# A change to a kernel

A Trainium2 kernel in raw Bass. Each change is traced through the code before it is run; then its result is given, and at the end why.

## The inputs

From the reference program:

~~~python
kernel_name = 'mk_decoder_preln_d2_seqx_r4_8cc0c0'
~~~

The reference program's inputs, by name, type and shape:

~~~text
x: float32 [8, 512, 256]
ctx_1024: float32 [8, 1024, 256]
L0_attn_A: float32 [64, 64]
L0_attn_dt_A: float32 []
L0_attn_B_w: float32 [64, 256]
L0_attn_B_b: float32 [64]
L0_attn_C_w: float32 [64, 256]
L0_attn_C_b: float32 [64]
L0_attn_D_w: float32 [256, 64]
L0_attn_D_b: float32 [256]
L0_attn_conv_w: float32 [256, 1, 3]
L0_attn_conv_b: float32 [256]
L0_attn_gate_w: float32 [512, 256]
L0_attn_gate_b: float32 [512]
L0_attn_ln_in_g: float32 [256]
L0_attn_ln_in_b: float32 [256]
L0_attn_ln_st_g: float32 [64]
L0_attn_ln_st_b: float32 [64]
L0_xattn_wq: float32 [256, 256]
L0_xattn_bq: float32 [256]
L0_xattn_wk: float32 [256, 256]
L0_xattn_bk: float32 [256]
L0_xattn_wv: float32 [256, 256]
L0_xattn_bv: float32 [256]
L0_xattn_wo: float32 [256, 256]
L0_xattn_bo: float32 [256]
L0_ffn_qweights: int32 [6, 256, 256]
L0_ffn_scales: float32 [6, 256, 16]
L0_ffn_biases: float32 [6, 256]
L0_ffn_lora_a: float32 [6, 32, 256]
L0_ffn_lora_b: float32 [6, 256, 32]
L0_ffn_ln_gamma: float32 [3, 256]
L0_ffn_ln_beta: float32 [3, 256]
L1_attn_qkv_w: float32 [768, 256]
L1_attn_qkv_b: float32 [768]
L1_attn_fc_w: float32 [256, 256]
L1_attn_fc_b: float32 [256]
L1_xattn_g1: float32 [256]
L1_xattn_b1: float32 [256]
L1_xattn_g2: float32 [256]
L1_xattn_b2: float32 [256]
L1_xattn_Wq: float32 [256, 1024]
L1_xattn_Wkv: float32 [256, 2048]
L1_xattn_Wout: float32 [1024, 256]
L1_ffn_w_gate: float32 [1024, 256]
L1_ffn_w_up: float32 [1024, 256]
L1_ffn_w_down: float32 [256, 1024]
~~~

## The kernel

This version passes the check below. Parts that the changes do not touch are left out, as marked.

~~~python
from contextlib import ExitStack
import concourse.bass as bass
from concourse import mybir
F32 = mybir.dt.float32
F32R = mybir.dt.float32r
BF16 = mybir.dt.bfloat16
I32 = mybir.dt.int32
ALU = mybir.AluOpType
ACT = mybir.ActivationFunctionType
AX = mybir.AxisListType
P = 128
B, T, D = 8, 512, 256
TC = 1024
NT = T // P
KD = D // P
S = 64
# ... lines 17 to 21 left out
HEADS = 16
DH = 16
GROUPS = 4
GH = HEADS // GROUPS
QPART = [0, 1, 0]
KPART = [0, 0, 1]
SLOTS = len(QPART)
STACK = SLOTS * DH
PARTS = max(QPART) + 1
XH = 16
XD = 64
# ... lines 33 to 37 left out
class Pools:
    def __init__(self, nc, ctx, tag):
        self.nc, self.ctx, self.tag = nc, ctx, tag
    def sb(self, name, shape, dt=F32):
        return self.ctx.enter_context(self.nc.sbuf_tensor(f"{self.tag}_{name}", shape, dt))
    def ps(self, name, shape, dt=F32):
        return self.ctx.enter_context(self.nc.psum_tensor(f"{self.tag}_{name}", shape, dt))
def sems(nc, ctx, tag, names):
    made = [nc.alloc_semaphore(f"{tag}_{n}") for n in names.split()]
    ctx.extend(made)
    return made
class NormBuffers:
    def __init__(self, nc, ctx, semctx, tag, tiles=NT):
        pool = Pools(nc, ctx, tag + "_ln")
        self.tiles = tiles
        self.stats = pool.sb("stats", [P, tiles, 6])
        self.mv = pool.sb("mv", [P, tiles, 2])
        self.turn = pool.sb("turn", [P, 1])
        self.var_eps = pool.sb("var_eps", [P, tiles])
        self.rstd = pool.sb("rstd", [P, tiles])
        (self.stats_done, self.mv_done, self.eps_added, self.rstd_done, self.normed) = sems(
            nc, semctx, tag + "_ln", "stats_done mv_done eps_added rstd_done normed")
# ... lines 60 to 93 left out
        for par in range(2):
            batch(2 * it + par, par, it, True)
    for par in range(2):
# ... lines 97 to 100 left out
class ContextWeights:
    def __init__(self, nc, ctx):
        pool_ = Pools(nc, ctx, "cw")
        self.xk = pool_.sb("xk", [P, 2, KD, XH * XD], F32R)
        self.xv = pool_.sb("xv", [P, 2, KD, XH * XD], F32R)
        self.kv0 = pool_.sb("kv0", [P, 2, 2, KD, D], F32R)
# ... lines 107 to 127 left out
def ssm_inputs(nc, io, g, semctx):
    with ExitStack() as ctx:
        pool_ = Pools(nc, ctx, "si")
# ... lines 131 to 159 left out
        first = NormBuffers(nc, ctx, semctx, "si1")
        second = NormBuffers(nc, ctx, semctx, "si2")
# ... lines 162 to 189 left out
        with nc.Block() as block:
            @block.sync
            def _(sp):
# ... lines 193 to 202 left out
                def load_weights(i):
                    if i:
                        sp.wait_ge(w_low_done, 2 * i)
                    if i < 4:
                        sp.dma_start(w_raw[:, :], io[("xwk", "xwv")[i // 2]][:, i % 2, :]).then_inc(w_raw_loaded, 16)
                    else:
                        for a, name in enumerate(("wk0", "wv0")):
                            sp.dma_start(w_raw[:, a * KD * D:(a + 1) * KD * D],
                                         io[name].rearrange("p k n -> p (k n)")).then_inc(w_raw_loaded, 16)
# ... lines 212 to 638 left out
JOBS, JOB_SLOTS, JOB_BANKS, PER_STEP = len(JOB_ORDER), 6, 6, 3
STEPS_PER_JOB = JOB_SLOTS // PER_STEP
K_RING, V_RING = 3, 4
# ... lines 642 to 646 left out
def scan(nc, io, g, semctx):
    with ExitStack() as ctx:
        pool_ = Pools(nc, ctx, "sc")
# ... lines 650 to 666 left out
        k_low = pool_.sb("k_low", [P, K_RING, T])
# ... lines 668 to 676 left out
        STORES = PARTS * KD
        cleared, u_ready, uT_ready, v_ready, sum_ready, sigma_ready, r_ready = sems(
# ... lines 679 to 682 left out
        with nc.Block() as block:
# ... lines 684 to 754 left out
            def _(pe):
                products = [(k, w_part, n_part) for w_part, n_part in ((0, 0), (1, 0), (0, 1)) for k in range(KD)]
                def product(n, j, i):
                    bank = (JOBS * n + j) % JOB_BANKS
# ... lines 759 to 873 left out
            def _(dve):
                dve.memset(hist[:, :, :, :], 0.0).then_inc(cleared, 1)
                dve.memset(eps[:, :], EPS).then_inc(cleared, 1)
                dve.memset(r[:, :], 1.0).then_inc(cleared, 1)
                dve.memset(u_t[:, :], 0.0).then_inc(cleared, 1)
                dve.wait_ge(cleared, 4)
# ... lines 880 to 900 left out
class ContextValues:
    def __init__(self, nc, ctx, semctx, tag, io, chunks):
        pool = Pools(nc, ctx, tag + "_cv")
        self.io, self.chunks = io, chunks
        self.parts = pool.sb("parts", [P, 2, 2, KD, T], F32R)
        self.kept_v = pool.sb("kept_v", [P, NT, T])
        self.banks = pool.ps("banks", [P, NT, T])
        self.ready, self.kept = sems(nc, semctx, tag + "_cv", "ready kept")
        self.loaded = sems(nc, semctx, tag + "_cv", "loaded_even loaded_odd")
        self.stored = sems(nc, semctx, tag + "_cv", " ".join(f"stored_{t}" for t in range(NT)))
    def load(self, sp, i):
# ... lines 912 to 914 left out
        for part, src in enumerate((self.io["norm_t"], self.io["ctx_low"])):
            sp.dma_start(self.parts[:, i % 2, part, :, :].bitcast(F32),
                         src[n // 2][:, :, n % 2 * T:(n % 2 + 1) * T]).then_inc(self.loaded[i % 2], 16)
# ... lines 918 to 940 left out
def ssm_outputs(nc, io, g, semctx):
    Y_STEPS = NT + 2
    with ExitStack() as ctx:
        pool_ = Pools(nc, ctx, "so")
# ... lines 945 to 955 left out
        q_low = pool_.sb("q_low", [P, KD, XH * XD], F32R)
        yt_ps = pool_.ps("yt_ps", [P, T])
        o_ps = pool_.ps("o_ps", [P, NT, D])
        cleared, w_loaded, sq_done, ms_done, eps_done, rs_done, y_step, yT_ready, yT_done, o_ready, o_added, o_gated = sems(
            nc, semctx, "so", "cleared w_loaded sq_done ms_done eps_done rs_done y_step yT_ready yT_done o_ready o_added o_gated")
        q_loaded, q_high_done, q_low_done, parts_stored = sems(nc, semctx, "so", "q_loaded q_high_done q_low_done parts_stored")
        values = ContextValues(nc, ctx, semctx, "so", io, range(B))
        w = g.context
        x_done = sems(nc, semctx, "so", "x_even x_odd")
        u_loaded = sems(nc, semctx, "so", " ".join(f"u_{n}" for n in range(B // 2)))
        with nc.Block() as block:
            @block.sync
            def _(sp):
                sp.wait_ge(cleared, 2)
                sp.dma_start(d_w[0:S, :], io["D_w"]).then_inc(w_loaded, 16)
                sp.dma_start(vec64[:, :, :], io["vec64"].partition_broadcast(P)).then_inc(w_loaded, 16)
# ... lines 972 to 986 left out
                for part, src in enumerate((q_high, q_low)):
                    for k in range(KD):
                        sp.dma_start(io["w_parts"][:, :, 0, part, k, :].rearrange("u p n -> p u n"),
                                     src[:, k, :].bitcast(F32).rearrange("p (u n) -> p u n", u=XPAIRS)).then_inc(parts_stored, 16)
                values.wait(sp)
                sp.wait_ge(parts_stored, 16 * 2 * KD)
            @block.tensor
            def _(pe):
                pe.wait_ge(w_loaded, 32)
# ... lines 996 to 1031 left out
                def add(b, par, it, has_next):
                    if b + 2 < B:
                        inverse_norms(b + 2)
                    pool.wait_ge(o_gated, b + 1)
                    xb = g.x[:, bass.ds(b * NT, NT), :]
                    pool.tensor_tensor(xb, xb, o[:, par, :, :], ALU.add).then_inc(x_done[par], 1)
                    if 1 <= b <= KD:
                        pool.wait_ge(q_high_done, 1)
                        pool.tensor_tensor(q_low[:, b - 1, :], q_raw[:, b - 1, :], q_high[:, b - 1, :].bitcast(F32),
                                           ALU.subtract).then_inc(q_low_done, 1)
# ... lines 1042 to 1045 left out
            def _(dve):
                dve.memset(d_w[:, :], 0.0).then_inc(cleared, 1)
                dve.memset(y[:, :, :], 0.0).then_inc(cleared, 1)
                dve.wait_ge(cleared, 2)
                dve.wait_ge(w_loaded, 32)
                dve.tensor_scalar(vec64[:, 2, :], vec64[:, 2, :], S ** 0.5, None, ALU.mult).then_inc(cleared, 1)
                dve.wait_ge(cleared, 3)
# ... lines 1053 to 1058 left out
                def times_c(b, par):
# ... lines 1060 to 1066 left out
                    dve.tensor_tensor(ys, ys, vec64[:, 3, :].unsqueeze(1).broadcast_to([P, NT, S]), ALU.add).then_inc(y_step, 1)
                    dve.wait_ge(y_step, Y_STEPS * b + NT + 1)
                    dve.tensor_tensor(ys, ys, g.c[:, bass.ds(b * NT, NT), :], ALU.mult).then_inc(y_step, 1)
                def batch(b, par, it, has_next):
# ... lines 1071 to 1074 left out
                    dve.tensor_tensor(o[:, par, :, :], o_ps[:, :, :],
                                      g.row("D_b").unsqueeze(1).broadcast_to([P, NT, D]), ALU.add).then_inc(o_added, 1)
                    if b + 2 < B:
                        normed_state(b + 2, par, it + 1)
                    dve.wait_ge(o_added, b + 1)
                    dve.tensor_tensor(o[:, par, :, :], o[:, par, :, :], g.gate[:, bass.ds(b * NT, NT), :],
                                      ALU.mult).then_inc(o_gated, 1)
                normed_state(0, 0, 0)
# ... lines 1083 to 1089 stand in the diff
        pool_ = Pools(nc, ctx, tag)
        w = [pool_.sb(f"w{i}", [P, KD, D]) for i in range(len(names))]
        if own_keys:
            w_hi = [pool_.sb(f"w_hi{i}", [P, KD, D], F32R) for i in range(len(names))]
# ... lines 1094 to 1099 left out
        qparts = pool_.sb("qparts", [P, 2, PARTS, KD, T], F32R)
        kparts = pool_.sb("kparts", [P, 2, PARTS, KD, T], F32R)
        v1 = pool_.sb("v1", [P, GROUPS, KT, GH, 32])
        norm = NormBuffers(nc, ctx, semctx, tag)
        tp = pool_.ps("tp", [P, KD, T])
        q_ps = pool_.ps("q_ps", [P, KD, T])
# ... lines 1106 to 1117 stand in the diff
        with nc.Block() as block:
            @block.sync
# ... lines 1120 to 1125 stand in the diff
                    if own_keys:
                        store_parts(sp, io[kstack], b, ((k_high, KD * (b + 1)), (k_low, KD * (b + 1))), kparts[:, par, :, :, :], k_stored[par])
# ... lines 1128 to 1139 stand in the diff
                    pe.wait_ge(norm.normed, NT * b + NT)
                    if b:
                        pe.wait_ge(x_high, KD * b)
                        if own_keys:
# ... lines 1144 to 1148 left out
                def project(b, i, ps, ready, low):
                    par = b % 2
                    for m in range(KD):
                        cols = slice(m * P, (m + 1) * P)
                        if b:
                            pe.wait_ge(low, KD * (b - 1) + m + 1)
                        for c in range(KD):
                            if own_keys:
# ... lines 1157 to 1162 left out
                def values(b):
                    par = b % 2
                    for r in range(VR):
                        if b:
                            pe.wait_ge(v_done, KT * (b - 1) + 2 * r + 2)
                        for i in range(2):
                            rows = slice((2 * r + i) * P, (2 * r + i + 1) * P)
# ... lines 1170 to 1176 left out
                for b in range(B):
# ... lines 1178 to 1184 left out
                    elif b == 0:
                        pe.wait_ge(w_loaded[Q], 16)
# ... lines 1187 to 1193 left out
            def _(act):
                def keep_turned(b):
# ... lines 1196 to 1201 left out
                    for c in range(KD):
                        act.activation((x_hi if own_keys else xT)[:, par, c, :], tp[:, c, :], ACT.Copy).then_inc(x_high, 1)
                def high_parts(b, full, ready, bias, parts, high, stored):
                    par = b % 2
                    act.wait_ge(stored[par], 16 * STORES * (b // 2))
                    for m in range(KD):
                        act.wait_ge(ready, KD * b + m + 1)
                        act.activation(parts[:, par, 0, m, :], full[:, m, :], ACT.Identity, bias=g.col(bias, m)).then_inc(high, 1)
                def keep_values(b):
                    act.wait_ge(ones_set, 1)
                    act.wait_ge(v_stored, 16 * b)
                    for r in range(VR):
                        act.wait_ge(v_ready, VR * b + r + 1)
                        for i in range(2):
                            act.activation(v1[:, :, 2 * r + i, :, 0:DH],
                                           v_ps[:, r, i, :].rearrange("p (g h d) -> p g h d", g=GROUPS, h=GH),
                                           ACT.Copy).then_inc(v_done, 1)
                if own_keys:
                    for i in range(len(names)):
                        act.wait_ge(w_loaded[i], 16)
                        act.activation(w_hi[i][:, :, :], w[i][:, :, :], ACT.Copy).then_inc(w_high, 1)
                keep_turned(0)
                for b in range(B):
                    if b + 1 < B:
                        keep_turned(b + 1)
                    high_parts(b, q_ps, q_ready, bq, qparts, q_high, q_stored)
                    if own_keys:
                        high_parts(b, k_ps, k_ready, bk, kparts, k_high, k_stored)
                        keep_values(b)
            @block.gpsimd
            def _(pool):
# ... lines 1233 to 1238 stand in the diff
                norm.on_gpsimd(pool, 1, g)
                if own_keys:
                    weight_low(K)
                    weight_low(V)
                    pool.memset(v1[:, :, :, :, :], 1.0).then_inc(ones_set, 1)
# ... lines 1244 to 1246 left out
            def _(dve):
                def moments(b):
                    norm.moments(dve, b, lambda j: g.x[:, b * NT + j, :])
                def apply(b):
                    dve.wait_ge(xT_ready, b)
                    if own_keys and b:
# ... lines 1253 to 1277 left out
                for b in range(B):
                    if own_keys and b + 1 < B:
# ... lines 1280 to 1283 left out
                    low_parts(b, q_ps, bq, qparts, q_high, q_low)
                    if b + 3 < B:
                        moments(b + 3)
                    if own_keys:
                        low_parts(b, k_ps, bk, kparts, k_high, k_low)
class Turns:
    def __init__(self, banks):
        self.banks, self.order, self.at = banks, [], {}
    def add(self, kind, n):
        self.at[kind, n] = len(self.order)
        self.order.append((kind, n))
    def bank(self, kind, n):
        return self.at[kind, n] % self.banks
# ... lines 1297 to 1303 stand in the diff
    assert MP == 2 * KT
    UNITS = B * GROUPS
    S_BANKS = 3
    AHEAD = 6
    OUT, TURN, BACK = 0, 2, 3
# ... lines 1309 to 1315 stand in the diff
        if kt == BACK and unit > 0 and unit % 2 == 0:
            yield "back", unit // 2 - 1
        if kt == OUT and unit > GROUPS:
            yield "project", unit - GROUPS - 1
    def pairs_of(unit, kt):
        first = MP * (unit + 1) + AHEAD + sum(PAIRS[:kt])
        pairs = [j for j in range(first, first + PAIRS[kt]) if j < MP * UNITS]
        if PAIRS[kt] == 1:
            return [], pairs, []
        if PAIRS[kt] == 2 and kt in (OUT, TURN):
# ... lines 1326 to 1334 stand in the diff
            for h in range(GH):
                s_turns.add("tile", GH * (unit * KT + kt) + h)
                if h == 1:
                    for j in early:
                        m_turns.add("max", j)
                    for kind, n in after(unit, kt):
                        (s_turns if kind == "back" else m_turns).add(kind, n)
            for j in late + behind:
                m_turns.add("max", j)
    m_turns.add("turn", UNITS - 1)
    s_turns.add("back", UNITS // 2 - 1)
    for n in range(UNITS - GROUPS - 1, UNITS):
# ... lines 1347 to 1361 stand in the diff
        on_t = pool_.sb("on_t", [P, 2, KD, T])
        bv_wide = pool_.sb("bv_wide", [P, KD, P])
        bias = pool_.sb("bias", [P, D])
# ... lines 1365 to 1388 stand in the diff
                eng.dma_start(qs[row:row + 1, unit % GROUPS, r, :].rearrange("p (k q) -> p k q", k=NT).bitcast(F32),
                              turned_neg[2 * i + r:P:32, :, :].rearrange("p x q -> p (x q)")).then_inc(shift_done, 16)
# ... lines 1391 to 1416 stand in the diff
                        shift_row(sp, unit + 1, i)
                    if beside and unit < beside.PIECES:
                        beside.load(sp, unit)
# ... lines 1420 to 1428 stand in the diff
                    before, i = s_turns.before(kind, n)
                    if before == "tile":
                        pe.wait_ge(p_done, i + 1)
                    elif before == "back":
                        pe.wait_ge(on_t_done, i + 1)
                    return s_ps[:, s_turns.bank(kind, n), :]
                def max_banks(kind, n):
                    before, i = m_turns.before(kind, n)
                    if before == "max":
                        pe.wait_ge(m_reduced, i + 1)
# ... lines 1439 to 1442 left out
                    elif before == "bias":
                        pe.wait_ge(bias_step, KD + 2)
                    return m_ps[:, m_turns.bank(kind, n), :, :]
                def max_pair(j):
                    unit, y = j // MP, j % MP
                    u, r, qt, half = unit % GROUPS, y // (NT * HALVES), y // HALVES % NT, y % HALVES
                    if y == 0:
                        pe.wait_ge(keys_loaded[u], KEY_LOADS * (unit // GROUPS + 1))
                    out = max_banks("max", j)
                    for i in range(2):
                        rows = slice(64 * i, 64 * i + STACK)
                        last = pe.matmul(out[:, i, :], qs[rows, u, r, qt:T:NT], ks[rows, u, r, half * T:(half + 1) * T],
                                         start=True, stop=True)
                    last.then_inc(m_ready, 1)
                def scores(unit, u, kt, h):
                    rows, r = slice(64 * (h % 2), 64 * (h % 2) + STACK + 1), h // 2
                    out = score_bank("tile", GH * (unit * KT + kt) + h)
                    pe.matmul(out, ks[rows, u, r, kt * P:(kt + 1) * P], qs[rows, u, r, :], start=True, stop=True).then_inc(s_ready, 1)
                def weigh(unit, u, kt):
                    if kt == 0:
                        pe.wait_ge(ot_done, unit)
                        pe.wait_ge(values_loaded[u], VALUE_LOADS * (unit // GROUPS + 1))
                    pe.wait_ge(p_done, GH * (unit * KT + kt + 1))
                    for h in range(GH):
                        last = pe.matmul(o_ps[32 * h:32 * h + 32, :], vs[:, u, kt, h, :], pr[:, 2 * (kt % 2) + h // 2, h % 2, :],
                                         start=(kt == 0), stop=(kt == KT - 1))
# ... lines 1469 to 1481 left out
                def project(n):
                    b, j = n // NT, n % NT
                    pe.wait_ge(on_t_done, KD * (b + 1))
                    out = max_banks("project", n)
                    for k in range(KD):
# ... lines 1487 to 1500 stand in the diff
                    pe.wait_ge(shift_done, 64 * (unit + 1))
                    for kt in range(KT):
                        early, late, behind = pairs_of(unit, kt)
                        scores(unit, u, kt, 0)
                        scores(unit, u, kt, 1)
                        for j in early:
                            max_pair(j)
# ... lines 1508 to 1515 left out
                        for j in late:
                            max_pair(j)
# ... lines 1518 to 1524 left out
                weigh(UNITS - 1, GROUPS - 1, KT - 1)
                turn(UNITS - 1)
                turn_back(UNITS // 2 - 1)
                for n in range(UNITS - GROUPS - 1, UNITS):
                    project(n)
            @block.scalar
            def _(act):
                def keep_output(unit):
                    act.wait_ge(pv_done, KT * (unit + 1))
                    act.wait_ge(turned, unit)
                    act.activation(ot[:, :], o_ps[:, :], ACT.Copy).then_inc(ot_done, 1)
                def keep_back(pair):
                    act.wait_ge(back, pair + 1)
                    if pair >= 2 * KD:
                        act.wait_ge(proj_ready, NT * (pair // KD - 1))
                    act.activation(on_t[:, pair // KD % 2, pair % KD, :], s_ps[:, s_turns.bank("back", pair), :], ACT.Copy).then_inc(on_t_done, 1)
                def weight(unit, kt, h):
                    n = GH * (unit * KT + kt) + h
# ... lines 1543 to 1550 stand in the diff
                    for kt in range(KT):
                        if kt == 1 and unit > 0:
                            keep_output(unit - 1)
                        if unit * KT + kt > 1:
                            act.wait_ge(pv_done, unit * KT + kt - 1)
# ... lines 1556 to 1559 left out
                                keep_back(n)
                        weight(unit, kt, 2)
                        weight(unit, kt, 3)
                keep_output(UNITS - 1)
# ... lines 1564 to 1570 stand in the diff
                    xb = g.x[:, b * NT:(b + 1) * NT, :]
                    pool.tensor_tensor(xb, xb, bias[:, :].unsqueeze(1).broadcast_to([P, NT, D]), ALU.add).then_inc(x_biased, 1)
                if beside:
                    beside.dequantise(pool)
            @block.vector
            def _(dve):
                def reduce_pair(j):
                    unit, y = j // MP, j % MP
                    r, qt, half = y // (NT * HALVES), y // HALVES % NT, y % HALVES
                    dve.wait_ge(m_ready, j + 1)
                    dve.tensor_reduce(mx[:, unit % 2, qt, r:GH:2, half], m_ps[:, m_turns.bank("max", j), :, :], AX.X,
                                      ALU.max).then_inc(m_reduced, 1)
                    if y == MP - 1:
                        negate(unit)
                def negate(unit):
                    dve.wait_ge(m_reduced, (unit + 1) * MP)
                    dve.wait_ge(neg_turned, unit)
                    dve.tensor_reduce(neg[:, :, 0:GH], mx[:, unit % 2, :, :, :], AX.X, ALU.max, negate=True).then_inc(neg_done, 1)
                    dve.wait_ge(neg_done, unit + 1)
                    dve.wait_ge(shift_done, 64 * unit)
                    dve.transpose(turned_neg[:, :, :].rearrange("p x q -> p q x"), neg[:, :, :]).then_inc(neg_turned, 1)
                def normalise(unit):
                    heads = m_ps[:, m_turns.bank("turn", unit), 0, :].rearrange("p (q h r) -> p q h r", q=NT, h=GH)
                    dve.wait_ge(turned, unit + 1)
                    dve.wait_ge(on_done, unit)
                    dve.reciprocal(inv[:, :, :], heads[:, :, :, DH]).then_inc(inv_done, 1)
                    dve.wait_ge(inv_done, unit + 1)
                    dve.wait_ge(back, unit // 2)
                    half = slice(64 * (unit % 2), 64 * (unit % 2) + 64)
                    dve.tensor_tensor(on[:, :, half].rearrange("p q (h d) -> p q h d", h=GH), heads[:, :, :, 0:DH],
                                      inv[:, :, :].unsqueeze(3).broadcast_to([P, NT, GH, DH]), ALU.mult).then_inc(on_done, 1)
                def add_output(n):
                    dve.wait_ge(proj_ready, n + 1)
                    dve.wait_ge(x_biased, n // NT + 1)
                    xj = g.x[:, n, :]
# ... lines 1606 to 1616 stand in the diff
                        for j in early:
                            reduce_pair(j)
                        for kind, n in after(unit, kt):
                            if kind == "turn":
# ... lines 1621 to 1626 left out
                for n in range(UNITS - GROUPS - 1, UNITS):
                    add_output(n)
FFN_BLOCKS = 3
# ... lines 1630 to 1632 left out
class LoraWeights:
    def __init__(self, nc, io, ctx):
        pool_ = Pools(nc, ctx, "fw")
        self.io = io
        self.w = pool_.sb("w", [P, 2 * FFN_BLOCKS, KD, D])
        self.la = pool_.sb("la", [RANK, 2 * FFN_BLOCKS, D])
        self.lb = pool_.sb("lb", [RANK, 2 * FFN_BLOCKS, D])
    def quantised(self, nc, ctx):
        pool_ = Pools(nc, ctx, "fq")
        self.q = pool_.sb("q", [P, 2 * FFN_BLOCKS, KD, D], I32)
        self.scl = pool_.sb("scl", [P, 2 * FFN_BLOCKS, KD, D])
    def semaphores(self, nc, semctx):
        self.loaded, self.scaled, self.dequant = sems(nc, semctx, "fw", "loaded scaled dequant")
    PIECES = 1 + 2 * FFN_BLOCKS
    def load(self, sp, piece):
# ... lines 1648 to 1653 left out
        for k in range(KD):
            src = self.io["ffn_s"][i, k * groups:(k + 1) * groups, :]
            sp.dma_start(self.scl[:, i, k, :], src.unsqueeze(1).broadcast_to([groups, GROUP, D])).then_inc(self.loaded, 16)
# ... lines 1657 to 1665 left out
def lora_ffn(nc, io, g, semctx, weights):
    W = 2 * FFN_BLOCKS
    STEPS = FFN_BLOCKS * B
    AHEAD = 4
    BACK = STEPS - B + 2
    with ExitStack() as ctx:
        pool_ = Pools(nc, ctx, "ff")
# ... lines 1673 to 1684 left out
        bias = pool_.sb("bias", [P, FFN_BLOCKS, D], F32R)
        ones = pool_.sb("ones", [P, P], F32R)
# ... lines 1687 to 1692 left out
        (cleared, bias_high, bias_low, lora_ready, w_added, w_high, w_low, in_ready, hT_copied, ht_high, ht_low, y_ready,
         tp_ready, act_done, act_high, act_low, o_ready, h_done, back_ready, x_done) = sems(
            nc, semctx, "ff", "cleared bias_high bias_low lora_ready w_added w_high w_low in_ready hT_copied ht_high ht_low "
# ... lines 1696 to 1704 left out
        with nc.Block() as block:
            @block.tensor
            def _(pe):
# ... lines 1708 to 1711 left out
                def tp_free(n):
                    if n == 0:
                        pe.wait_ge(hT_copied, AHEAD)
                    elif enters_at(n - 1) is not None:
                        pe.wait_ge(hT_copied, n + AHEAD)
# ... lines 1717 to 1733 left out
                def first_linear(n):
# ... lines 1735 to 1742 left out
                    for j in range(NT):
                        rows = slice(j * P, (j + 1) * P)
# ... lines 1745 to 1799 left out
            def _(act):
# ... lines 1801 to 1826 left out
                act.wait_ge(cleared, 2)
                act.activation(bias[0:1, :, :], g.rows[0:1, FFN_ROW:FFN_ROW + FFN_BLOCKS, :], ACT.Copy).then_inc(bias_high, 1)
                act.activation(bias_hi[32:33, :, :], g.rows[32:33, FFN_ROW:FFN_ROW + FFN_BLOCKS, :], ACT.Copy).then_inc(bias_high, 1)
# ... lines 1830 to 1953 left out
class LatentWeights:
    def __init__(self, nc, io, ctx):
        pool_ = Pools(nc, ctx, "lw")
        self.io = io
        self.w_v = pool_.sb("w_v", [P, KD, XH * XD])
        self.w_o = pool_.sb("w_o", [P, XPAIRS, D])
        self.nT = pool_.sb("nT", [P, KD, T])
# ... lines 1961 to 1967 left out
def latent_inputs(nc, io, g, semctx, weights):
    with ExitStack() as ctx:
        pool_ = Pools(nc, ctx, "li")
# ... lines 1971 to 1978 left out
        values = ContextValues(nc, ctx, semctx, "li", io, range(B, 2 * B))
# ... lines 1980 to 2051 left out
def latent_attention(nc, io, g, semctx, weights):
# ... lines 2053 to 2055 left out
    PARTS = 2
# ... lines 2057 to 2062 left out
    with ExitStack() as ctx:
        pool_ = Pools(nc, ctx, "la")
        w_v, w_o, nT = weights.w_v, weights.w_o, weights.nT
# ... lines 2066 to 2074 left out
        ones = pool_.sb("ones", [P, XD])
# ... lines 2076 to 2080 left out
        on = pool_.sb("on", [P, T])
        m_ps = pool_.ps("m_ps", [P, 2, T])
# ... lines 2083 to 2108 left out
        with nc.Block() as block:
# ... lines 2110 to 2147 left out
            def _(pe):
# ... lines 2149 to 2170 left out
                def max_pair(unit, b, p, i):
                    par = p % 2
                    c, qt = pair_of(i)
                    if i == 0:
                        pe.wait_ge(high_done, PARTS * QK * (unit + 1))
                    if c == 0 and qt == 0:
                        pe.wait_ge(ctx_high[par], 32 * (b * (XPAIRS // 2) + p // 2 + 1))
                    if i == 1:
                        pe.wait_ge(v_done, unit + 1)
                    if unit or i >= 2:
                        pe.wait_ge(m_reduced, unit * NM + bank_free(i))
                    for h in range(2):
                        rows = slice(XD * h, XD * h + XD)
                        last = pe.matmul(pair_banks(i)[:, h, :], q_hl[rows, par, h, qt * P:(qt + 1) * P],
                                         k_hh[rows, par, h, c * T:(c + 1) * T], start=True, stop=True)
                    last.then_inc(m_ready, 1)
# ... lines 2187 to 2191 left out
                def scores(unit, par, st, h):
# ... lines 2193 to 2195 left out
                    keys = slice(st * P, (st + 1) * P)
                    bank = (2 * st + h) % 3
# ... lines 2198 to 2289 left out
            def _(act):
# ... lines 2291 to 2293 left out
                def high_parts(unit, par, i):
                    act.wait_ge(proj_ready, PROJ * unit + i + 1)
                    for h in range(2):
                        rows = slice(XD * h, XD * h + XD)
# ... lines 2298 to 2367 left out
            def _(dve):
# ... lines 2369 to 2372 left out
                def low_parts(unit, par, i):
                    for h in range(2):
                        rows = slice(XD * h, XD * h + XD)
# ... lines 2376 to 2441 left out
INNER = 1024
ROUND = 1.5 * 2.0 ** 23
QMAX = 127.0
def ternary_ffn(nc, io, g, semctx):
    KI = INNER // P
    with ExitStack() as ctx:
        pool_ = Pools(nc, ctx, "tf")
        raw = pool_.sb("raw", [P, 3, KD * INNER])
        wq = [pool_.sb(f"wq{i}", [P, KD * INNER], BF16) for i in range(3)]
# ... lines 2451 to 2453 left out
        ones = pool_.sb("ones", [P, P])
# ... lines 2455 to 2479 left out
        w_loaded = sems(nc, semctx, "tf", "gate_loaded up_loaded down_loaded")
# ... lines 2481 to 2489 left out
        with nc.Block() as block:
            @block.sync
            def _(sp):
                for i, name in enumerate(("w_gate", "w_up", "w_down")):
                    sp.dma_start(raw[:, i, :], io[name].rearrange("p k n -> p (k n)")).then_inc(w_loaded[i], 16)
# ... lines 2495 to 2499 left out
            def _(pe):
# ... lines 2501 to 2530 left out
                def first():
# ... lines 2532 to 2544 left out
                pe.matmul(y_ps[:, 0:4], ones[:, :], asum[:, :], start=True, stop=True).then_inc(sum_ready, 1)
                tiles(pe, first, rest)
            @block.scalar
            def _(act):
# ... lines 2549 to 2564 left out
                def first():
# ... lines 2566 to 2582 left out
            def _(dve):
# ... lines 2584 to 2628 left out
                def weights():
                    for i in range(3):
                        dve.wait_ge(w_loaded[i], 16)
# ... lines 2632 to 2643 left out
                    for i in range(3):
                        dve.tensor_scalar(wq[i][:, :], raw[:, i, :], 1.0, None, ALU.min).then_inc(w_done, 1)
                def first():
                    dve.memset(ones[:, :], 1.0).then_inc(setup, 1)
# ... lines 2648 to 2673 left out
class Shared:
    def __init__(self, nc, ctx):
        pool_ = Pools(nc, ctx, "g")
        self.x = pool_.sb("x", [P, B * NT, D])
        self.ident = pool_.sb("ident", [P, P])
        self.ident_bf = pool_.sb("ident_bf", [P, P], BF16)
        self.neg_half = pool_.sb("neg_half", [P, 16])
        self.eps = pool_.sb("eps", [P, 16])
        self.sum_eps = pool_.sb("sum_eps", [P, 16])
        self.cols = pool_.sb("cols", [P, len(COLS), KD])
        self.rows = pool_.sb("rows", [P, len(ROWS), D])
    def col(self, name, c):
        return self.cols[:, COLS.index(name), c:c + 1]
    def row(self, name):
        return self.rows[:, ROWS.index(name), :]
def phase(nc, io, g, program, *args):
    used = []
    program(nc, io, g, used, *args)
    nc.clear_and_free_semaphores(used)
    nc.all_engine_barrier()
def build(nc, io):
    for name, shape in (("ctx_low", (B, P, KD, TC)), ("k_high", (B, XPAIRS, P, TC)), ("k_low", (B, XPAIRS, P, TC)),
                        ("xv", (B, XPAIRS, P, CT, P)), ("xv_parts", (P, 2, KD, T)),
                        ("q_rows", (B, PARTS, D, T)), ("k0_rows", (2 * B, PARTS, D, T)), ("k1_rows", (B, PARTS, D, T))):
        io[name] = nc.dram_tensor(f"scratch_{name}", shape, F32, kind="Internal").ap()
    with ExitStack() as ctx:
        g = Shared(nc, ctx)
        phase(nc, io, g, constants)
        with ExitStack() as ssm:
            pool_ = Pools(nc, ssm, "ssm")
            g.gate = pool_.sb("gate", [P, B * NT, D])
            g.c = pool_.sb("c", [P, B * NT, S])
            g.trans = pool_.sb("trans", [P, S])
            g.context = ContextWeights(nc, ssm)
# ... lines 2708 to 2722 stand in the diff
            phase(nc, io, g, latent_attention, weights)
        phase(nc, io, g, ternary_ffn)
def _layout(a):
# ... lines 2726 to 2738 left out
    rows = [gb[:256], a["L0_attn_D_b"], a["L0_xattn_bo"], fb[0], fb[2], fb[4], a["L1_attn_fc_b"]]
# ... lines 2740 to 2778 left out
    io = {n: nc.dram_tensor(f"in_{n}", v.shape, mybir.dt.from_np(v.dtype), kind="ExternalInput").ap() for n, v in laid.items()}
    for n, (shape, dt) in _SCRATCH.items():
        io[n] = nc.dram_tensor(f"scratch_{n}", shape, {"float32": F32, "bfloat16": BF16}[dt], kind="Internal").ap()
# ... lines 2782 to 2785 left out
~~~

## The check

Each version is built for the chip and then run in the instruction-level simulator with its race detector on. The run must end, and the outputs must be finite and agree with the reference within bounds. A version can fail by a data race, a semaphore race, a deadlock, NaN or inf, wrong values, a read of memory that it has not written, or a refusal by the build. The simulator fills memory that was never written with NaN and refuses most reads of bytes that still belong to an earlier tile. The race detector takes semaphore waits and drains, with what follows from them, as order. Queue order serves between TensorE's matmuls and transposes, except in the row-tile case below; on another engine it does not order a compute instruction's write after an earlier compute instruction's read, whatever the distance. It also counts as data races, when nothing orders them, two engines on one PSUM bank and 32-partition quadrant, reads included; two matmuls from different row tiles of one tiling mode into one bank and quadrant; and two Pool instructions in which different Q7 cores both read or both write the same 16 partitions, the cores being counted from each operand's start partition. A wait on an engine's compute instruction covers its earlier compute instructions. Most reads of SBUF or PSUM bytes last written under another tensor's name are refused, padding included.

## Change 1, to the kernel above

~~~diff
--- before.py
+++ after.py
@@ -1083,7 +1083,84 @@
                 times_c(0, 0)
                 normed_state(1, 1, 0)
                 batches_unrolled(batch)
-def attention_inputs(nc, io, g, semctx, tag, own_keys, wq, wk, wv, bq, bk, qstack, kstack, vaug):
+class AttentionLoads:
+    def __init__(self, nc, io, ctx, tag, keys, own_keys, qstack, kstack, vaug, wo):
+        pool_ = Pools(nc, ctx, tag)
+        self.io, self.own_keys, self.halves = io, own_keys, keys // T
+        self.q_rows, self.k_rows, self.values, self.wo = io[qstack], io[kstack], io[vaug], io[wo]
+        self.w_o = pool_.sb("w_o", [P, KD, D])
+        self.qs = pool_.sb("qs", [P, GROUPS, 2, T], F32R)
+        self.ks = pool_.sb("ks", [P, GROUPS, 2, keys], F32R)
+        self.vs = pool_.sb("vs", [P, GROUPS, keys // P, GH, 32])
+        self.ones = pool_.sb("ones", [1, T])
+        self.used = []
+        self.w_loaded, self.ones_set, self.ones_loaded = sems(nc, self.used, tag, "w_loaded ones_set ones_loaded")
+        self.keys_loaded = sems(nc, self.used, tag, " ".join(f"keys_loaded{u}" for u in range(GROUPS)))
+        self.values_loaded = sems(nc, self.used, tag, " ".join(f"values_loaded{u}" for u in range(GROUPS)))
+        self.q_stored = sems(nc, self.used, tag, "q_stored_even q_stored_odd")
+        self.k_stored = sems(nc, self.used, tag, "k_stored_even k_stored_odd")
+        self.v_stored, = sems(nc, self.used, tag, "v_stored")
+        self.key_loads, self.value_loads = 16 * 2 * SLOTS * (1 + self.halves), 16 * self.halves
+    def load_weights(self, sp):
+        sp.dma_start(self.w_o[:, :, :], self.wo).then_inc(self.w_loaded, 16)
+    def load_ones(self, sp):
+        sp.wait_ge(self.ones_set, 1)
+        for i in range(2):
+            row = 64 * i + STACK
+            sp.dma_start(self.ks[row:row + 1, :, :, :].rearrange("p g r (k t) -> p (g r k) t", t=T).bitcast(F32),
+                         self.ones[:, :].unsqueeze(1).broadcast_to([1, GROUPS * 2 * self.halves, T])).then_inc(self.ones_loaded, 16)
+    def load_queries(self, sp, b, u):
+        for i in range(2):
+            heads = slice(u * GH + i, (u + 1) * GH, 2)
+            for s in range(SLOTS):
+                rows = slice(64 * i + s * DH, 64 * i + (s + 1) * DH)
+                src = self.q_rows[b, QPART[s]].rearrange("(h d) t -> h d t", d=DH)[heads]
+                sp.dma_start(self.qs[rows, u, :, :].bitcast(F32), src.rearrange("h d t -> d h t")).then_inc(self.keys_loaded[u], 16)
+    def load_keys(self, sp, b, u):
+        for i in range(2):
+            heads = slice(u * GH + i, (u + 1) * GH, 2)
+            for s in range(SLOTS):
+                rows = slice(64 * i + s * DH, 64 * i + (s + 1) * DH)
+                for half in range(self.halves):
+                    src = self.k_rows[b * self.halves + half, KPART[s]].rearrange("(h d) t -> h d t", d=DH)[heads]
+                    sp.dma_start(self.ks[rows, u, :, half * T:(half + 1) * T].bitcast(F32),
+                                 src.rearrange("h d t -> d h t")).then_inc(self.keys_loaded[u], 16)
+    def load_values(self, sp, b, u):
+        for half in range(self.halves):
+            sp.dma_start(self.vs[:, u, half * NT:(half + 1) * NT, :, :].rearrange("p k h r -> p (k h r)"),
+                         self.values[b * self.halves + half, u]).then_inc(self.values_loaded[u], 16)
+    def load_early(self, sp):
+        self.load_weights(sp)
+        self.load_ones(sp)
+        if not self.own_keys:
+            for u in range(2):
+                self.load_keys(sp, 0, u)
+                self.load_values(sp, 0, u)
+    def load_beside(self, sp, b):
+        if b == 2:
+            sp.wait_ge(self.q_stored[0], 16 * PARTS * KD)
+            if self.own_keys:
+                sp.wait_ge(self.k_stored[0], 16 * PARTS * KD)
+                sp.wait_ge(self.v_stored, 16)
+        if 2 <= b < 2 + GROUPS:
+            u = b - 2
+            self.load_queries(sp, 0, u)
+            if self.own_keys:
+                self.load_keys(sp, 0, u)
+                self.load_values(sp, 0, u)
+    def load_late(self, sp):
+        if not self.own_keys:
+            for u in range(2, GROUPS):
+                self.load_keys(sp, 0, u)
+                self.load_values(sp, 0, u)
+    def wait_stored(self, sp):
+        for par in range(2):
+            sp.wait_ge(self.q_stored[par], 16 * PARTS * KD * (B // 2))
+            if self.own_keys:
+                sp.wait_ge(self.k_stored[par], 16 * PARTS * KD * (B // 2))
+        if self.own_keys:
+            sp.wait_ge(self.v_stored, 16 * B)
+def attention_inputs(nc, io, g, semctx, tag, own_keys, wq, wk, wv, bq, bk, qstack, kstack, vaug, loads):
     KT = NT
     names = (wq, wk, wv) if own_keys else (wq,)
     with ExitStack() as ctx:
@@ -1106,12 +1183,11 @@
         k_ps = pool_.ps("k_ps", [P, KD, T])
         v_ps = pool_.ps("v_ps", [P, 2, 2, D])
         (w_high, w_low, ones_set, xT_ready, x_high, x_low, x_added, q_ready, k_ready, v_ready, q_high, k_high, q_low, k_low,
-         v_done, v_stored) = sems(
+         v_done) = sems(
             nc, semctx, tag, "w_high w_low ones_set xT_ready x_high x_low x_added q_ready k_ready v_ready q_high k_high "
-            "q_low k_low v_done v_stored")
+            "q_low k_low v_done")
         w_loaded = sems(nc, semctx, tag, " ".join(f"w_loaded{i}" for i in range(len(names))))
-        q_stored = sems(nc, semctx, tag, "q_stored_even q_stored_odd")
-        k_stored = sems(nc, semctx, tag, "k_stored_even k_stored_odd")
+        q_stored, k_stored, v_stored = loads.q_stored, loads.k_stored, loads.v_stored
         VR = KT // 2
         STORES = PARTS * KD
         Q, K, V = range(3)
@@ -1120,6 +1196,7 @@
             def _(sp):
                 for i, name in enumerate(names):
                     sp.dma_start(w[i][:, :, :], io[name]).then_inc(w_loaded[i], 16)
+                loads.load_early(sp)
                 for b in range(B):
                     par = b % 2
                     store_parts(sp, io[qstack], b, ((q_high, KD * (b + 1)), (q_low, KD * (b + 1))), qparts[:, par, :, :, :], q_stored[par])
@@ -1128,12 +1205,8 @@
                         sp.wait_ge(v_done, KT * b + KT)
                         sp.dma_start(io[vaug][b].rearrange("g p n -> p g n"),
                                      v1[:, :, :, :, :].rearrange("p g k h r -> p g (k h r)")).then_inc(v_stored, 16)
-                for par in range(2):
-                    sp.wait_ge(q_stored[par], 16 * STORES * (B // 2))
-                    if own_keys:
-                        sp.wait_ge(k_stored[par], 16 * STORES * (B // 2))
-                if own_keys:
-                    sp.wait_ge(v_stored, 16 * B)
+                    loads.load_beside(sp, b)
+                loads.wait_stored(sp)
             @block.tensor
             def _(pe):
                 def turn(b):
@@ -1233,6 +1306,7 @@
                 def weight_low(i):
                     pool.wait_ge(w_high, i + 1)
                     pool.tensor_tensor(w_lo[i][:, :, :], w[i][:, :, :], w_hi[i][:, :, :].bitcast(F32), ALU.subtract).then_inc(w_low, 1)
+                pool.memset(loads.ones[:, :], 1.0).then_inc(loads.ones_set, 1)
                 norm.on_gpsimd(pool, 0, g)
                 if own_keys:
                     weight_low(Q)
@@ -1297,7 +1371,7 @@
     def before(self, kind, n):
         i = self.at[kind, n] - self.banks
         return self.order[i] if i >= 0 else (None, 0)
-def attention(nc, io, g, semctx, tag, keys, qstack, kstack, vaug, wo, bo, bv, beside=None):
+def attention(nc, io, g, semctx, tag, keys, loads, bo, bv, beside=None):
     KT = keys // P
     HALVES = keys // T
     MP = GH // 2 * NT * HALVES
@@ -1309,7 +1383,7 @@
     PAIRS = {8: (2, 2, 2, 2, 2, 2, 2, 2), 4: (1, 3, 1, 3)}[KT]
     assert sum(PAIRS) == MP
     scale = DH ** -0.5
-    KEY_LOADS, VALUE_LOADS = 16 * 2 * SLOTS * (1 + HALVES), 16 * HALVES
+    KEY_LOADS, VALUE_LOADS = loads.key_loads, loads.value_loads
     def after(unit, kt):
         if kt == TURN and unit > 0:
             yield "turn", unit - 1
@@ -1326,9 +1400,9 @@
             return pairs[0:1], [], pairs[1:2]
         return pairs[0:1], pairs[1:2], pairs[2:]
     s_turns, m_turns = Turns(S_BANKS), Turns(2)
-    m_turns.add("bias", 0)
     for j in range(MP + AHEAD):
         m_turns.add("max", j)
+    m_turns.add("bias", 0)
     for unit in range(UNITS):
         for kt in range(KT):
             early, late, behind = pairs_of(unit, kt)
@@ -1347,15 +1421,11 @@
         m_turns.add("project", n)
     with ExitStack() as ctx:
         pool_ = Pools(nc, ctx, tag)
-        w_o = pool_.sb("w_o", [P, KD, D])
-        qs = pool_.sb("qs", [P, GROUPS, 2, T], F32R)
-        ks = pool_.sb("ks", [P, GROUPS, 2, keys], F32R)
-        vs = pool_.sb("vs", [P, GROUPS, KT, GH, 32])
+        w_o, qs, ks, vs = loads.w_o, loads.qs, loads.ks, loads.vs
         pr = pool_.sb("pr", [P, 4, 2, T])
         mx = pool_.sb("mx", [P, 2, NT, GH, HALVES])
         neg = pool_.sb("neg", [P, NT, 32])
         turned_neg = pool_.sb("turned_neg", [P, 32, NT])
-        ones = pool_.sb("ones", [1, T])
         ot = pool_.sb("ot", [P, T])
         inv = pool_.sb("inv", [P, NT, GH])
         on = pool_.sb("on", [P, NT, P])
@@ -1365,24 +1435,14 @@
         m_ps = pool_.ps("m_ps", [P, 2, 2, T])
         s_ps = pool_.ps("s_ps", [P, S_BANKS, T])
         o_ps = pool_.ps("o_ps", [P, T])
-        (w_loaded, ones_set, ones_loaded, cleared, m_ready, m_reduced, neg_done, neg_turned, shift_done, s_ready, p_done,
+        (cleared, m_ready, m_reduced, neg_done, neg_turned, shift_done, s_ready, p_done,
          pv_done, ot_done, turned, inv_done, on_done, back, on_t_done, bias_step, proj_ready, x_biased, x_done) = sems(
-            nc, semctx, tag, "w_loaded ones_set ones_loaded cleared m_ready m_reduced neg_done neg_turned shift_done s_ready "
+            nc, semctx, tag, "cleared m_ready m_reduced neg_done neg_turned shift_done s_ready "
             "p_done pv_done ot_done turned inv_done on_done back on_t_done bias_step proj_ready x_biased x_done")
-        keys_loaded = sems(nc, semctx, tag, " ".join(f"keys_loaded{u}" for u in range(GROUPS)))
-        values_loaded = sems(nc, semctx, tag, " ".join(f"values_loaded{u}" for u in range(GROUPS)))
+        w_loaded, ones_loaded, keys_loaded, values_loaded = loads.w_loaded, loads.ones_loaded, loads.keys_loaded, loads.values_loaded
+        semctx.extend(loads.used)
         if beside:
             beside.semaphores(nc, semctx)
-        def load_keys(eng, b, u, i):
-            heads = slice(u * GH + i, (u + 1) * GH, 2)
-            for s in range(SLOTS):
-                rows = slice(64 * i + s * DH, 64 * i + (s + 1) * DH)
-                src = io[qstack][b, QPART[s]].rearrange("(h d) t -> h d t", d=DH)[heads]
-                eng.dma_start(qs[rows, u, :, :].bitcast(F32), src.rearrange("h d t -> d h t")).then_inc(keys_loaded[u], 16)
-                for half in range(HALVES):
-                    src = io[kstack][b * HALVES + half, KPART[s]].rearrange("(h d) t -> h d t", d=DH)[heads]
-                    eng.dma_start(ks[rows, u, :, half * T:(half + 1) * T].bitcast(F32),
-                                  src.rearrange("h d t -> d h t")).then_inc(keys_loaded[u], 16)
         def shift_row(eng, unit, i):
             row = 64 * i + STACK
             for r in range(2):
@@ -1391,26 +1451,9 @@
         with nc.Block() as block:
             @block.sync
             def _(sp):
-                def load_values(b, u):
-                    for half in range(HALVES):
-                        sp.dma_start(vs[:, u, half * NT:(half + 1) * NT, :, :].rearrange("p k h r -> p (k h r)"),
-                                     io[vaug][b * HALVES + half, u]).then_inc(values_loaded[u], 16)
-                sp.dma_start(w_o[:, :, :], io[wo]).then_inc(w_loaded, 16)
-                load_keys(sp, 0, 0, 0)
-                sp.wait_ge(ones_set, 1)
-                for i in range(2):
-                    row = 64 * i + STACK
-                    sp.dma_start(ks[row:row + 1, :, :, :].rearrange("p g r (k t) -> p (g r k) t", t=T).bitcast(F32),
-                                 ones[:, :].unsqueeze(1).broadcast_to([1, GROUPS * 2 * HALVES, T])).then_inc(ones_loaded, 16)
-                load_keys(sp, 0, 1, 0)
-                load_values(0, 0)
                 sp.wait_ge(neg_turned, 1)
                 shift_row(sp, 0, 0)
-                load_values(0, 1)
-                for u in range(2, GROUPS):
-                    for i in range(2):
-                        load_keys(sp, 0, u, i)
-                    load_values(0, u)
+                loads.load_late(sp)
                 for unit in range(UNITS - 1):
                     sp.wait_ge(neg_turned, unit + 2)
                     for i in range(2):
@@ -1420,9 +1463,9 @@
                     if unit > 0 and unit + GROUPS <= UNITS:
                         b, u = (unit - 1) // GROUPS + 1, (unit - 1) % GROUPS
                         sp.wait_ge(pv_done, KT * unit)
-                        for i in range(2):
-                            load_keys(sp, b, u, i)
-                        load_values(b, u)
+                        loads.load_queries(sp, b, u)
+                        loads.load_keys(sp, b, u)
+                        loads.load_values(sp, b, u)
             @block.tensor
             def _(pe):
                 def score_bank(kind, n):
@@ -1487,14 +1530,14 @@
                         last = pe.matmul(out[:, 0, 0:D], on_t[:, b % 2, k, j * P:(j + 1) * P], w_o[:, k, :],
                                          start=(k == 0), stop=(k == KD - 1))
                     last.then_inc(proj_ready, 1)
+                for j in range(MP + AHEAD):
+                    max_pair(j)
                 pe.wait_ge(w_loaded, 16)
                 pe.wait_ge(bias_step, KD)
                 out = max_banks("bias", 0)
                 for k in range(KD):
                     last = pe.matmul(out[:, 0, 0:D], bv_wide[:, k, :], w_o[:, k, :], start=(k == 0), stop=(k == KD - 1))
                 last.then_inc(bias_step, 1)
-                for j in range(MP + AHEAD):
-                    max_pair(j)
                 pe.wait_ge(ones_loaded, 32)
                 for unit in range(UNITS):
                     u = unit % GROUPS
@@ -1543,8 +1586,6 @@
                     act.wait_ge(s_ready, n + 1)
                     act.activation(pr[:, 2 * (kt % 2) + h // 2, h % 2, :], s_ps[:, s_turns.bank("tile", n), :], ACT.Exp,
                                    scale=scale).then_inc(p_done, 1)
-                load_keys(act, 0, 0, 1)
-                load_keys(act, 0, 1, 1)
                 act.wait_ge(neg_turned, 1)
                 shift_row(act, 0, 1)
                 for unit in range(UNITS):
@@ -1564,7 +1605,6 @@
                 keep_back(UNITS // 2 - 1)
             @block.gpsimd
             def _(pool):
-                pool.memset(ones[:, :], 1.0).then_inc(ones_set, 1)
                 pool.memset(neg[:, :, :], 0.0).then_inc(cleared, 1)
                 pool.wait_ge(bias_step, KD + 2)
                 for b in range(B):
@@ -1606,11 +1646,11 @@
                     dve.tensor_tensor(xj, xj, m_ps[:, m_turns.bank("project", n), 0, 0:D], ALU.add).then_inc(x_done, 1)
                 for k in range(KD):
                     dve.tensor_copy(bv_wide[:, k, :], g.col(bv, k).broadcast_to([P, P])).then_inc(bias_step, 1)
-                dve.wait_ge(bias_step, KD + 1)
-                dve.tensor_tensor(bias[:, :], m_ps[:, m_turns.bank("bias", 0), 0, 0:D], g.row(bo), ALU.add).then_inc(bias_step, 1)
                 dve.wait_ge(cleared, 1)
                 for j in range(MP + AHEAD):
                     reduce_pair(j)
+                dve.wait_ge(bias_step, KD + 1)
+                dve.tensor_tensor(bias[:, :], m_ps[:, m_turns.bank("bias", 0), 0, 0:D], g.row(bo), ALU.add).then_inc(bias_step, 1)
                 for unit in range(UNITS):
                     for kt in range(KT):
                         early, late, behind = pairs_of(unit, kt)
@@ -2708,15 +2748,18 @@
             phase(nc, io, g, ssm_inputs)
             phase(nc, io, g, scan)
             phase(nc, io, g, ssm_outputs)
-        phase(nc, io, g, attention_inputs, "ci", False, "wq0", None, None, "bq0", None, "q_rows", None, None)
         with ExitStack() as lora:
             weights = LoraWeights(nc, io, lora)
-            with ExitStack() as quantised:
-                weights.quantised(nc, quantised)
-                phase(nc, io, g, attention, "ca", TC, "q_rows", "k0_rows", "vaug0", "wo0", "bo0", "bv0", weights)
+            with ExitStack() as first:
+                loads = AttentionLoads(nc, io, first, "cl", TC, False, "q_rows", "k0_rows", "vaug0", "wo0")
+                phase(nc, io, g, attention_inputs, "ci", False, "wq0", None, None, "bq0", None, "q_rows", None, None, loads)
+                weights.quantised(nc, first)
+                phase(nc, io, g, attention, "ca", TC, loads, "bo0", "bv0", weights)
             phase(nc, io, g, lora_ffn, weights)
-        phase(nc, io, g, attention_inputs, "ai", True, "wq1", "wk1", "wv1", "bq1", "bk1", "q_rows", "k1_rows", "vaug1")
-        phase(nc, io, g, attention, "aa", T, "q_rows", "k1_rows", "vaug1", "wo1", "fc_b", "bv1")
+        with ExitStack() as second:
+            loads = AttentionLoads(nc, io, second, "al", T, True, "q_rows", "k1_rows", "vaug1", "wo1")
+            phase(nc, io, g, attention_inputs, "ai", True, "wq1", "wk1", "wv1", "bq1", "bk1", "q_rows", "k1_rows", "vaug1", loads)
+            phase(nc, io, g, attention, "aa", T, loads, "fc_b", "bv1")
         with ExitStack() as latent:
             weights = LatentWeights(nc, io, latent)
             phase(nc, io, g, latent_inputs, weights)
~~~

### Trace

1. The hunks in order.
- A new class `AttentionLoads` owns w_o, qs, ks, vs, ones and their load semaphores, plus q_stored, k_stored and v_stored.
- `attention_inputs` takes `loads`, and its tuple loses v_stored.
- Its SP program adds `load_early`, `load_beside(sp, b)` and `wait_stored`.
- Its Pool program adds `memset(loads.ones)`.
- `attention` takes `loads`. The "bias" turn moves behind the first MP + AHEAD max turns, on PE and DVE too.
- The ACT and SP initial loads go, and `load_late` stands after the first shift row.
- Pool's ones memset goes from `attention`.
- In `build`, LoraWeights and the loads are made before "ci", and quantised after it.

2. Names and arity. The shortened tuple in `attention_inputs` has 15 targets and its string 15 names. In `attention` it is 19 against 19. Calls match signatures: `"ca", TC, loads, "bo0", "bv0", weights` fills tag, keys, loads, bo, bv, beside. Tags "cl" and "al" give names distinct from ci, ca, ai, aa, la and li.

3. Do load counts meet the PE waits? For cl, halves = 2, so key_loads = 16·2·3·3 = 288. `load_queries` issues 6 DMAs and `load_keys` 12, which is 18·16 = 288. Groups 0 and 1 get keys in `load_early`; groups 2 and 3 in `load_late`. Queries for u = 0..3 come at b = 2..5, inside B = 8. For al, halves = 1: 6 + 6 DMAs give 192 = 16·2·3·2. Values give 32 and 16. Every count closes.

4. Can `sp.wait_ge(self.q_stored[0], 64)` at b = 2 be met by batch 2's stores? SP has already issued those stores on the same semaphore. Batch 0 gives 4 DMAs, 64 in all. Batch 2's stores carry the condition `(q_high, KD * (b + 1))` = 6. ACT reaches q_high 5 and 6 only after `act.wait_ge(stored[par], 16 * STORES * (b // 2))`, which is 64. So batch 0's four stores have landed before any batch 2 store is issued, and no mixture can arise. `store_parts` itself is left out, but both conditions are passed to it. k_stored has the same chain through the k call of `high_parts`.

5. The same for v_stored ≥ 16 at b = 2. SP's v store for b waits `v_done, KT * b + KT`, and `keep_values(b)` waits `v_stored, 16 * b` first. Before store 2 is issued, 32 has been reached. The read of vaug1[0] follows store 0 on a real chain.

6. Do the early reads touch DRAM being written? Later stores go to q_rows[b], k1_rows[b] and vaug1[b] with b ≥ 1, whereas the early reads take index 0. Reads of q_rows[b ≥ 1] happen in the attention phase, after `wait_stored` (64·4 = 256 per parity) and the barrier. For cl, k0_rows and vaug0 at indexes 0 and 1 come from phases ended by a barrier; their writers are in left-out lines. In the second use, q_rows is overwritten only after ca has observed its keys_loaded counts.

7. Who writes `ones` before its DMA reads it? Pool's `memset(loads.ones[:, :], 1.0).then_inc(loads.ones_set, 1)` writes under the same name, and SP waits ones_set ≥ 1. That memset is first on Pool, so SP's wait depends on nothing downstream. The ones DMA writes ks rows 48 and 112; `load_keys` writes 0..47 and 64..111, disjoint. PE still waits `ones_loaded, 32`.

8. DMAs in flight when ci ends: their semaphores are in `loads.used`, not in ci's list, so ci does not clear them. Targets stay allocated in `first`. `semctx.extend(loads.used)` clears them after attention, where PE has waited w_loaded, ones_loaded, keys_loaded and values_loaded, and SP had waited ones_set and the stores. Nothing remains pending at the clear.

9. Does a later key load disturb a slot? In attention at unit = 1, SP waits `pv_done, KT * unit` before reloading slot 0. PE saw keys_loaded[0] ≥ 288 before unit 0's first product, so batch 1's increments cannot complete batch 0's count. At the last trip, unit + GROUPS = 32 gives unit 28: b = 7, u = 3. Every slot is filled.

10. Start of attention. SP first waits neg_turned ≥ 1. That needs 16 pairs for TC, from slot 0, loaded in ci. PE continues to pair 21, slot 1, loaded in ci too. For T, MP = 8 and pairs 0..13 use slots 0 and 1. No pair before the bias needs `load_late`. Shift rows remain 2 DMAs on SP and 2 on ACT, 64, as `shift_done, 64 * (unit + 1)` asks.

11. The moved bias turn. For TC, indexes 0..21 are max and 22 is bias, bank pair 0; its predecessor is max 20, so PE waits m_reduced ≥ 21. DVE reduces all 22 pairs before waiting bias_step ≥ 3, so it does not block PE. Index 23 has predecessor max 21. Index 24 has predecessor bias and waits `bias_step, KD + 2` = 4, which DVE posts before its unit loop. For T the bias is index 14, again pair 0, and the same pattern holds. Turns beyond the bias keep their old index.

12. PSUM clash at the bias. Max products use 48-row operands starting at 0 and 64, the bias 128 rows. The m_reduced ≥ 21 wait orders the bias's write into that pair after DVE's finished read of max 20, which followed m_ready ≥ 21. DVE reads the bias only after PE's increment, and PE re-enters that pair after bias_step 4. No collision is left.

13. `neg` is cleared before the first negate because `dve.wait_ge(cleared, 1)` stays ahead of the reductions. The bias vector is read by Pool only after bias_step ≥ 4.

14. Space in ci, the new peak candidate: cl loads 2 + 16 + 32 + 16 + 2 = 68 KiB, LoraWeights 24, g.x 32, visible ci buffers 2 + 16 + 16 + 8 = 42, so 166 KiB plus shared rows and left-out turned-x buffers. About 42 KiB is left of roughly 208. Lines 1094 to 1099 and the length of ROWS are unseen, so the total cannot be formed. The ai phase carries 44 KiB of loads without LoraWeights. Quantised is made after ci's buffers are freed, so ca's total stays about as before.

15. Weighing: no fault follows from the printed lines. The riskiest access is the DMA read of q_rows[0] at b = 2, closed by ACT's `act.wait_ge(stored[par], ...)` ahead of the q_high that batch 2's stores need. Remaining doubt lies in ci's space and left-out lines. The forecast is that the version passes.

Verdict before the run: it passes the check (chance of passing: 83 in 100).

### Result

The version passed the check. It also gave the right result on a Trainium2 chip.

## Why change 1 passed

A near version failed with a data race:

~~~text
RaceCondition: Single-core race (core 0)
WRITE(ca_pr) without proper synchronization with prior op READ(ci_qparts) that updates cl_q_stored_odd to 208, but this WRITE only waited on cl_q_stored_odd >= 192 since its last clear or decrement (152 increments before that are not counted). The prior op is SDMA packets on HWDGE queue of SP (qSPDynamicHW) engines 0,1,2,3,4,5,6,7,8,9,10,11,12,13,14,15 (#735 on engine 0).
[cut]
~~~

From that version to this one:

~~~diff
--- before.py
+++ after.py
@@ -1207,4 +1207,5 @@
                                      v1[:, :, :, :, :].rearrange("p g k h r -> p g (k h r)")).then_inc(v_stored, 16)
                     loads.load_beside(sp, b)
+                loads.wait_stored(sp)
             @block.tensor
             def _(pe):
@@ -1454,5 +1455,4 @@
                 shift_row(sp, 0, 0)
                 loads.load_late(sp)
-                loads.wait_stored(sp)
                 for unit in range(UNITS - 1):
                     sp.wait_ge(neg_turned, unit + 2)
~~~

The place that could most easily break is the end of `attention_inputs`, where its buffers are freed while SP's last stores may still be reading them. `qparts` belongs to that function's own `ExitStack`. In `attention`, ACT writes `pr`; by the message, `ca_pr` covers bytes of `ci_qparts`.

The stores now count on `loads.q_stored`. The line that keeps this right is `loads.wait_stored(sp)` after the batch loop in SP's program. It requires `16 * PARTS * KD * (B // 2)`, that is 16·2·2·4 = 256, on each parity before the phase's closing `all_engine_barrier()`.

The near version had that call in `attention`, after `loads.load_late(sp)`. Nothing then held ACT's write to `pr` behind the last stores. ACT's own newest wait on the odd semaphore was `act.wait_ge(stored[par], 16 * STORES * (b // 2))` at b = 7, which is 64·3 = 192. Batch 7's first store raises the count to 208. The message names exactly this: the write waited for ≥ 192 and the read updates to 208.

The deciding rule comes from the message and the DMA page: a partial count does not show a DMA done, its full completion count does, so reused source bytes that nothing else orders after the DMA need that wait. The kernel before this change had the same 256 waits inside the phase.

The trace in hindsight. The counts 288, 192, 64 and 256, the turn indexes 22 and 14, and the 166 KiB partial sum all recount correctly.

Step 6 quotes the deciding call, "after `wait_stored` (64·4 = 256 per parity) and the barrier", but uses it only for DRAM reads of `q_rows`. Step 8 follows the targets and semaphores of DMAs in flight, not the freed source `qparts`. Step 15 names the b = 2 read as riskiest, so the SBUF reuse at the phase boundary was never stated.

Steps 4, 6 and 14 leaned partly on left-out lines: the body of `store_parts`, the writers of `k0_rows` and `vaug0`, and the unseen ci buffers. The pass settles the space doubt.

To carry over. When a change moves DMA semaphores to an object that outlives a phase, check that the phase still waits for the full count of every store reading its own buffers before they are freed, not only for the DRAM data or the semaphore clear.
